# A change to a kernel

A Trainium2 kernel in raw Bass. Each change is traced through the code before it is run; then its result is given, and at the end why.

## The inputs

The reference program's inputs, by name, type and shape:

~~~text
L0_attn_x: float32 [1, 8192, 512]
L0_attn_in_proj_w: float32 [2, 2048, 512]
L0_attn_conv_w: float32 [2, 1024, 1, 4]
L0_attn_conv_b: float32 [2, 1024]
L0_attn_x_proj_w: float32 [2, 64, 1024]
L0_attn_dt_proj_w: float32 [2, 1024, 32]
L0_attn_dt_proj_b: float32 [2, 1024]
L0_attn_A_log: float32 [2, 1024, 16]
L0_attn_D: float32 [2, 1024]
L0_attn_out_proj_w: float32 [2, 512, 1024]
L0_ffn_ln_gamma: float32 [512]
L0_ffn_ln_beta: float32 [512]
L0_ffn_mu: float32 [512, 16, 16]
L0_ffn_scale: float32 [1]
L0_ffn_w1: float32 [16, 512, 128]
L0_ffn_b1: float32 [16, 128]
L0_ffn_w2: float32 [16, 128, 512]
L0_ffn_b2: float32 [16, 512]
~~~

## The kernel

This version passes the check below. Parts that the changes do not touch are left out, as marked.

~~~python
from contextlib import ExitStack
import concourse.bass as bass
from concourse import mybir
ALU = mybir.AluOpType
ACT = mybir.ActivationFunctionType
AX_X = mybir.AxisListType.X
F32 = mybir.dt.float32
P = 128
D_MODEL = 512
D_INNER = 1024
STATES = 16
TAPS = 4
RANK = 32
SEQ = 8192
LAYERS = 2
T = 512
J = T // P
NC = SEQ // T
KD = D_MODEL // P
NB = D_INNER // P
HB = NB // 2
GROUPS = 2 * STATES
SCANS = GROUPS * HB
XD = RANK + 2 * STATES
PAR = STATES + TAPS + 3
LN_EPS = 1e-5
NORM_EPS = 1e-12
EXPERTS = 16
SLOTS = 256
HID = 128
RING = 2
# ... lines 32 to 39 stand in the diff
PRODUCTS = {"delta": 1, "conv_half": KD, "conv": TAPS, "out": NB, "x_proj": NB, "delta_next": 1, "turn_c": 1, "gate": KD, "norm": 1}
# ... lines 41 to 51 stand in the diff
HEAD_EXP_AT = {51: ('exp', 1), 117: ('exp_next', 0)}
BFIRST_AT = 24
NORM_SLOTS = (10, 11, 13, 14, 20, 22, 25, 27, 28, 30, 31, 51, 52, 53, 56)
NORM_STEPS = [("sum", j) for j in range(J)] + [("mean", 0)] + [("square", j) for j in range(J)] + [("log", 0), ("rstd", 0)] + [
              ("scale", j) for j in range(J)]
NORM_AT = dict(zip(NORM_SLOTS, NORM_STEPS))
BIAS_AT = 22
# ... lines 59 to 67 stand in the diff
H_RING = 3
B_RING = 2
DEC_RING = 4
BU_RING = 3
def turn_tiles():
    order, carried = [[] for _ in range(SLOTS_BODY)], []
    for s in range(SLOTS_BODY):
        k, j = divmod(s - SUM_LAG, J)
        order[s].append(("state", (k - 1) % GROUPS, j))
        if k < 1:
            carried.append(order[s][-1])
        for hf in range(2):
            if s in Y_AT[hf]:
                order[s].append(("y", hf, Y_AT[hf].index(s)))
                if hf == 1:
# ... lines 83 to 89 stand in the diff
    room = [r + whole / (SLOTS_BODY - 3) for r in room]
    slot, left, end_of = 0, room[0], {}
    work, take = [[] for _ in range(SLOTS_BODY)], [[] for _ in range(2 * SLOTS_BODY)]
    for i, (kind, x, earliest) in enumerate(ORDER):
        if kind == "conv":
            earliest = max(earliest, end_of["conv_half", x] + CONV_LAG + TAKE_LATER.get(("conv_half", x), 0))
        if kind == "x_proj":
            earliest = end_of["conv", NB - 1] + TAKE_LATER.get(("conv", NB - 1), 0) + TAKE_LAG + SILU_LATER[1] + 4
        if kind in ("turn_c", "delta_next"):
            earliest = end_of["x_proj", 0] + XDBL_LAG + TAKE_LATER.get(("x_proj", 0), 0)
        slots = []
        for q in range(PRODUCTS[kind]):
            while left < WEIGHT.get(kind, 1.0) / 2 or slot < earliest:
                slot += 1
                left = min(left, 1.0) + room[slot]
            slots.append(slot)
            left -= WEIGHT.get(kind, 1.0)
        for at in sorted(set(slots)):
            lo = slots.index(at)
            work[at].append((kind, x, i, lo, lo + slots.count(at)))
        end = end_of[kind, x] = slots[-1]
        late = end + TAKE_LAG + TAKE_LATER.get((kind, x), 0)
        if kind == "conv_half":
            take[late - TAPS_LEAD].append(("taps", x, i))
        take[late].append((kind, x, i))
        if kind.startswith("delta") and x % 2 == 1:
            for q, part in enumerate(("exp", "ln")):
                take[late + 1 + q].append((part + kind[5:], x // 2, i))
        if kind == "conv" and x % HB == HB - 1:
            take[late + SILU_LATER[x // HB]].append(("silu_u", x // HB, i))
        if kind == "gate" and x % HB == HB - 1:
            take[late + SILU_LATER[2 + x // HB]].append(("silu_z", x // HB, i))
    return work, take, end_of
WORK, TAKE, END_OF = timetable()
def tiles(first, last, norms):
    kept = [i for i, (kind, _, _) in enumerate(ORDER)
# ... lines 126 to 140 stand in the diff
HALF_C = STATES // 2
C_AT = (108, 10)
class Turns:
    def __init__(self, order):
        self.order = order
        self.index = {t: i for i, t in enumerate(self.order)}
        self.by_dve, self.by_act, dve, act = {}, {}, 0, 0
        for t in self.order:
            self.by_dve[t], self.by_act[t] = dve, act
            if by_act(t):
                act += 1
            else:
                dve += 1
        self.n_dve, self.n_act = dve, act
        self.before, self.at_end = {}, [None] * TURNS
        for t in self.order:
            self.before[t], self.at_end[BANK[t]] = self.at_end[BANK[t]], t
# ... lines 158 to 170 stand in the diff
SUMS_FIRST = [op for op in SUMS if op not in SUMS_CARRIED]
EVERY = [tile for slot in TURN_AT for tile in slot]
# ... lines 173 to 178 stand in the diff
        self.layer = layer
        self.first, self.last = at_start and layer == 0, at_end and layer == LAYERS - 1
        self.enters, self.leaves = at_start and layer > 0, at_end and layer < LAYERS - 1
        self.layer_before = layer - self.enters
        self.layer_next = layer + self.leaves
        self.norms = norms
        self.place, self.n_tiles = tiles(self.first, self.last, norms)
        self.turns = FIRST_TURNS if self.first else END_TURNS if over else ALL_TURNS
        self.sums = SUMS_FIRST if self.first else SUMS_CARRIED if over else SUMS
    def has(self, what):
        return not (self.first and what in NOT_FIRST or self.last and what in NOT_LAST or what == "norm" and not self.norms)
def all_chunks(eng, run):
    for layer in range(LAYERS):
        start, end = layer * NC, layer * NC + NC - 1
        run(start, Kind(layer, at_start=True, norms=layer == 0))
        for G in range(start + 1, end):
            run(G, Kind(layer, norms=G + NORM_AHEAD < NC))
        run(end, Kind(layer, at_end=True))
PROJ_BASE = [PROJ_PROLOGUE]
all_chunks(None, lambda G, kind: PROJ_BASE.append(PROJ_BASE[G] + kind.n_tiles))
def proj_base(G, kind):
    return PROJ_BASE[G]
def turn_base(G, kind):
    return 0 if kind.first else G * TURN_TILES + (TURN_FIRST - TURN_TILES)
def dve_base(G, kind):
    return 0 if kind.first else G * ALL_TURNS.n_dve + (FIRST_TURNS.n_dve - ALL_TURNS.n_dve)
def act_base(G, kind):
    return 0 if kind.first else G * ALL_TURNS.n_act + (FIRST_TURNS.n_act - ALL_TURNS.n_act)
def sum_base(G, kind):
    return 0 if kind.first else G * len(SUMS) + (len(SUMS_FIRST) - len(SUMS))
def mamba_stack(nc, ctx, d, rstd, nmr):
# ... lines 210 to 220 left out
    neg_a = sb("neg_a", [P, STATES, NB])
# ... lines 222 to 224 left out
    ident = sb("ident_m", [P, P])
# ... lines 226 to 231 left out
    delta = sb("delta", [P, NB, T])
# ... lines 233 to 235 left out
    c_next = sb("c_next", [P, J, STATES])
    c_now = sb("c_now", [P, J, STATES])
# ... lines 238 to 240 left out
    h_last = sb("h_last", [P, GROUPS * HB])
    h_first = sb("h_first", [P, 2, STATES, HB])
    a_first = sb("a_first", [P, STATES, HB])
    b_first = sb("b_first", [P, STATES])
    prod = sb("prod", [P, 3, 2, HB * P])
    acc = sb("acc", [P, 2, J, HB * P])
# ... lines 247 to 292 left out
    turn_full = sem("turn_full")
    x_done = sem("x_done")
    v_done = sem("v_done")
    vsum_set = sem("vsum_set")
# ... lines 297 to 308 left out
    G_END = LAYERS * NC
# ... lines 310 to 313 left out
    def y_turned(G, kind, hf, b):
        if hf == 1:
            old = ("y", 0, b + 2) if b < 2 else ("y", 1, b - 2)
            behind = b < 2
        else:
            if b < 2 and kind.first:
                return None
            old, behind = ("y", 1, b + 2) if b < 2 else ("y", 0, b - 2), False
# ... lines 322 to 327 left out
    def _(sp):
# ... lines 329 to 335 left out
        def load_a(l):
            sp.dma_start(par[:, 0:STATES, :], d["par"][l, :, 0:STATES, :]).then_inc(a_weights_in, 16)
# ... lines 338 to 351 left out
        def load_x(dst, G, layer, done):
# ... lines 353 to 357 left out
            sp.dma_start(dst[:], d["xt"][bass.ds(G, 1)].rearrange("a p k t -> (a p) k t")).then_inc(done, 16)
# ... lines 359 to 361 left out
        def load_b(G, k):
            n = G * GROUPS + k
            sp.wait_ge(bu_set, G * PAIRS + (2 * (k - B_RING) + 2 + C_BU))
# ... lines 365 to 376 left out
        def load_u(G, kind, hf, b):
# ... lines 378 to 381 left out
            if free is not None:
                sp.wait_ge(turn_full, free)
            sp.dma_start(u_back[:, n % 2, :], d["u_rows"][X, :, hf * HB + b, :]).then_inc(uback_in[n % 2], 16)
        def body(G, kind, before_last=False):
# ... lines 386 to 436 left out
        for hf in range(2):
            store_u(0, hf)
        for layer in range(LAYERS):
            start, end = layer * NC, layer * NC + NC - 1
# ... lines 441 to 444 left out
            body(end, Kind(layer, at_end=True))
        for b in range(HB):
            load_u(G_END, Kind(LAYERS - 1, over=True), 1, b)
        sp.wait_ge(out_stored, 16 + LAYERS * NC * KD * 16)
    @block.tensor
    def _(pe):
        pe.wait_ge(ident_set, 2)
        def parts(out, operands, part, count):
            for n in range(*part):
                lhs, rhs = operands(n)
                mm = pe.matmul(out[0:lhs.shape[1], :], lhs, rhs, start=n == 0, stop=n == count - 1)
            if part[1] == count:
                mm.then_inc(proj_full, 1)
        def conv_half(out, X, layer, b, part):
# ... lines 459 to 465 left out
        def conv(out, X, b, part):
# ... lines 467 to 469 left out
        def x_proj(out, X, layer, part):
# ... lines 471 to 474 left out
        def gate(out, G, layer, b, part):
# ... lines 476 to 479 left out
        def out_proj(out, ydone, layer, o, part):
            if o == 0 and part[0] == 0:
                pe.wait_ge(out_weights_in, layer * 16 + 16)
                pe.wait_ge(x_done, ydone)
# ... lines 484 to 487 left out
        def turn_c(out, X):
            pe.wait_ge(xdbl_set, X + 1)
            for j in range(J):
                mm = pe.transpose(out[:, j * P:(j + 1) * P], xdbl[:, j * P:(j + 1) * P], ident[:])
            mm.then_inc(proj_full, 1)
# ... lines 493 to 499 left out
        def turn_bank(G, kind, tile):
            turns, dve, act = kind.turns, dve_base(G, kind), act_base(G, kind)
            user = turns.before[tile]
            if user is None and not kind.first:
                turns, dve, act = ALL_TURNS, dve - ALL_TURNS.n_dve, act - ALL_TURNS.n_act
                user = turns.at_end[BANK[tile]]
            if user is not None and by_act(user):
                pe.wait_ge(v_done, act + (turns.by_act[user] + 1 + C_PROD))
            if user is not None and not by_act(user):
                pe.wait_ge(x_done, dve + (turns.by_dve[user] + 1 + C_TURN))
            return turn[:, BANK[tile], :]
        def turn_states(out, G, k, j):
            if j == 0:
                pe.wait_ge(scanned, G * SLOTS_BODY + (HB * k + HB + C_SCAN))
# ... lines 514 to 527 stand in the diff
            what, x, j = tile
            out = turn_bank(G, kind, tile)
# ... lines 530 to 536 stand in the diff
            for j in range(J):
                mm = pe.transpose(out[:, j * P:(j + 1) * P], x_gate[:, j, k * P:(k + 1) * P], ident[:])
            mm.then_inc(proj_full, 1)
        def prologue_bank(n):
            if n >= RING:
                pe.wait_ge(proj_done, n + 1 - RING + C_PROJ)
            return proj[:, n % RING, :]
        X, n = 0, 0
        for k in range(KD):
            turn_rows(prologue_bank(n), 0, k)
            n += 1
        for b in range(NB):
            conv_half(prologue_bank(n), X, 0, b, (0, KD))
# ... lines 550 to 553 left out
        x_proj(prologue_bank(n), X, 0, (0, NB))
        n += 1
        turn_c(prologue_bank(n), X)
# ... lines 557 to 560 left out
        def body(G, kind):
            for s in range(SLOTS_BODY):
                for tile in TURN_AT[s]:
                    if tile in kind.turns.index:
                        turn_tile(G, kind, tile)
                for what, x, i, lo, hi in WORK[s]:
# ... lines 567 to 569 left out
                    if what == "delta":
                        delta_proj(out, G, kind.layer, x)
                    if what == "delta_next":
                        delta_proj(out, G + 1, kind.layer_next, x)
                    if what == "conv_half":
                        conv_half(out, G + 1, kind.layer_next, x, (lo, hi))
                    if what == "conv":
                        conv(out, G + 1, x, (lo, hi))
                    if what == "out":
                        ydone = dve_base(G, kind) + (kind.turns.by_dve["y", 1, HB - 1] + 1 + C_TURN)
                        out_proj(out, ydone, kind.layer_before, x, (lo, hi))
                    if what == "norm":
                        turn_rows(out, G + NORM_AHEAD, x)
                    if what == "x_proj":
                        x_proj(out, G + 1, kind.layer_next, (lo, hi))
                    if what == "turn_c":
                        turn_c(out, G + 1)
                    if what == "gate":
                        gate(out, G, kind.layer, x, (lo, hi))
        all_chunks(pe, body)
        end = Kind(LAYERS - 1, over=True)
        for tile in CARRIED:
            turn_tile(G_END, end, tile)
        done = proj_base(G_END - 1, end) + Kind(LAYERS - 1, at_end=True).n_tiles
        for o in range(KD):
            pe.wait_ge(proj_done, done + o + 1 - RING + C_PROJ)
            out_proj(proj[:, o % RING, :], dve_base(G_END, end) + END_TURNS.by_dve["y", 1, HB - 1] + 1 + C_TURN, LAYERS - 1, o, (0, NB))
    @block.scalar
    def _(act):
# ... lines 599 to 602 left out
        act.sem_inc(v_done, C_PROD)
# ... lines 604 to 608 left out
        def set_a(G, layer):
# ... lines 610 to 612 left out
            act.activation(neg_a[:], par[:, 0:STATES, :], ACT.Exp).then_inc(a_set, 1)
# ... lines 614 to 620 left out
        def set_d(G, kind, hf, b):
# ... lines 622 to 625 left out
            if free is not None:
                act.wait_ge(turn_full, free)
            act.activation(d_diag[:, n % 2, :], ident[:], ACT.Copy, scale=par[:, PAR - 1, hf * HB + b:hf * HB + b + 1]).then_inc(dd_set, 1)
# ... lines 629 to 634 left out
        def conv_half(src, freed, X, b):
# ... lines 636 to 642 left out
        def conv(src, X, b):
# ... lines 644 to 650 left out
        def x_proj(src, X):
# ... lines 652 to 656 left out
            act.dma_start(d["b_rows"][bass.ds(X, 1)].rearrange("a n t -> (a n) t"),
                          xdbl[RANK:RANK + STATES, :]).then_inc(b_stored, 16)
            act.dma_start(d["b_row_first"][X].rearrange("(n o) -> n o", o=1),
                          xdbl[RANK:RANK + STATES, 0:1]).then_inc(bfirst_stored, 16)
            act.copy(spare[:], src[:, 0:1]).then_inc(proj_done, 1)
        def turn_c(src, X):
            act.copy(c_next[:], src.rearrange("p (j r) -> p j r", j=J)[:, :, RANK + STATES:XD]).then_inc(proj_done, 1)
        def delta_parts(src, X, b):
            if b % HB == 0:
                act.wait_ge(bu_set, X * PAIRS + (b // HB * (PAIRS // 2) - PAIRS // 2 + C_BU))
            act.activation(w[:, b, :], src, ACT.Abs)
            act.activation(delta[:, b, :], src, ACT.Relu).then_inc(proj_done, 1)
        def softplus_exp(X, freed, pair):
            act.wait_ge(proj_done, freed)
            act.activation(w[:, 2 * pair:2 * pair + 2, :], w[:, 2 * pair:2 * pair + 2, :], ACT.Exp, scale=-1.0).then_inc(exp_set, 1)
        def softplus_ln(X, pair):
            act.wait_ge(exp_set, X * HB + (pair + 1))
            act.activation(w[:, 2 * pair:2 * pair + 2, :], w[:, 2 * pair:2 * pair + 2, :], ACT.Ln, bias=1.0).then_inc(softplus_set, 1)
        def gate(src, b):
# ... lines 676 to 685 left out
        def norm(X, what, j):
# ... lines 687 to 706 left out
            if what == "scale":
# ... lines 708 to 710 left out
                at = X * J + j
                ins = act.activation(x_gate[:, j, :], x_gate[:, j, :], ACT.Identity, scale=rstd[:, at:at + 1], bias=nmr[:, at:at + 1])
# ... lines 713 to 721 left out
        def decay_of(G, kind, k, b):
            hf, n = divmod(k, STATES)
# ... lines 724 to 727 left out
            act.activation(decay[:, (G * SLOTS_BODY + s) % DEC_RING, 1:T], delta[:, blk, 1:T], ACT.Exp,
                           scale=neg_a[:, n, blk:blk + 1]).then_inc(decay_set, 1)
        def head(G, p):
            k, pr = divmod(p, 2)
            hf, n = divmod(k, STATES)
            if p % (PAIRS // 2) == 0:
                act.wait_ge(hfirst_set, 2 * G + hf + 1)
            act.wait_ge(scanned, G * SLOTS_BODY + (2 * (p - BU_RING) + 2 + C_SCAN))
            act.copy(bu[:, (G * PAIRS + p) % BU_RING, :, 0], h_first[:, hf, n, 2 * pr:2 * pr + 2]).then_inc(head_set, 1)
        def first_exp(n):
            act.wait_ge(exponent_set, n + 1)
            act.activation(a_first[:], a_first[:], ACT.Exp).then_inc(afirst_set, 1)
        def product(G, kind, tile):
            _, k, j = tile
            q, n = k // 2, k % STATES
# ... lines 743 to 753 stand in the diff
            lo = part * HALF_C
            act.copy(c_now[:, :, lo:lo + HALF_C], c_next[:, :, lo:lo + HALF_C]).then_inc(c_set, 1)
        def save_last(G, k):
            act.wait_ge(scanned, G * SLOTS_BODY + (HB * k + HB + C_SCAN))
            act.copy(h_last[:, HB * k:HB * k + HB], h[:, (G * GROUPS + k) % H_RING, :, T - 1]).then_inc(hlast_set, 1)
        exp_tables()
        X, n = 0, 0
        clear_halo(0, C_PROJ)
        act.wait_ge(heads_zero, 1)
        def first_tile(n):
            act.wait_ge(proj_full, n + 1)
            return proj[:, n % RING, :]
        for slot in NORM_AT:
            norm(0, *NORM_AT[slot])
# ... lines 768 to 771 left out
        for b in range(NB):
            if b > 1:
                act.wait_ge(first_conv, b - 1)
            conv_half(first_tile(n), n + C_PROJ, X, b)
            n += 1
            for what, j in late[b * 2:b * 2 + 2]:
                norm(1, what, j)
# ... lines 779 to 782 left out
        for hf in range(2):
            act.wait_ge(first_conv, hf * HB + HB)
            silu_u(n + C_PROJ, hf)
        x_proj(first_tile(n), X)
        n += 1
        turn_c(first_tile(n), X)
# ... lines 789 to 795 left out
        for pair in range(HB // 2):
            softplus_exp(X, n + C_PROJ, pair)
            softplus_ln(X, pair)
        set_a(0, 0)
        def take_tiles(G, position, kind, now, behind):
            for what, x, i in TAKE[position]:
                if what.startswith("taps"):
                    if kind.has("conv_half"):
                        taps(kind.layer_next, x)
                    continue
                if not kind.has({"silu_u": "conv", "silu_z": "gate", "exp": "delta", "ln": "delta",
                                 "exp_next": "delta_next", "ln_next": "delta_next"}.get(what, what)):
                    continue
                place = kind.place[i] - (kind.n_tiles if behind else 0)
# ... lines 810 to 814 left out
                if what == "delta":
# ... lines 816 to 820 left out
                if what == "conv_half":
                    conv_half(src, freed, G + 1, x)
                if what == "conv":
                    conv(src, G + 1, x)
# ... lines 825 to 828 left out
                if what == "norm":
                    store_turned(src, G + NORM_AHEAD, x, freed + 1)
                if what == "x_proj":
                    x_proj(src, G + 1)
                if what == "turn_c":
                    turn_c(src, G + 1)
                if what == "delta_next":
# ... lines 836 to 840 left out
                if what == "gate":
                    gate(src, x)
                if what == "silu_z":
                    silu_z(freed + 1, x)
        def body(G, kind):
            if kind.enters:
                set_a(G, kind.layer)
            if kind.leaves:
                last_half = ORDER.index(("conv_half", NB - 1, 0))
                clear_halo(kind.layer + 1, proj_base(G - 1, Kind(kind.layer)) + (last_half + 1 + C_PROJ))
            for k in range(GROUPS):
                for b in range(HB):
# ... lines 853 to 857 left out
                    if s in HEAD_EXP_AT:
                        what, hf = HEAD_EXP_AT[s]
                        X = G + what.endswith("_next")
                        if X < G_END and X % NC > 0:
                            first_exp(heads_before(X, hf))
                    if b == 0 and k > 1:
                        save_last(G, k - 2)
                    if b == 0 and k < 2 and not kind.first:
                        save_last(G - 1, GROUPS + k - 2)
                    for tile in V_TAKE[s]:
                        if tile in kind.turns.index:
                            product(G, kind, tile)
# ... lines 870 to 882 stand in the diff
                        norm(G + NORM_AHEAD, *NORM_AT[s])
                    if not kind.first:
                        take_tiles(G - 1, SLOTS_BODY + s, Kind(kind.layer_before), (G, kind), True)
                    take_tiles(G, s, kind, (G, kind), False)
        all_chunks(act, body)
        last = Kind(LAYERS - 1, at_end=True)
        for position in range(SLOTS_BODY, 2 * SLOTS_BODY):
            take_tiles(G_END - 1, position, last, (G_END - 1, last), False)
        for tile in CARRIED:
            if by_act(tile):
                product(G_END, Kind(LAYERS - 1, over=True), tile)
        for b in range(HB):
            set_d(G_END, Kind(LAYERS - 1, over=True), 1, b)
        for o in range(KD):
            base = proj_base(G_END - 1, last) + last.n_tiles
            act.wait_ge(proj_full, base + o + 1)
            out_proj(proj[:, o % RING, :], base + o + 1 + C_PROJ, G_END - 1, o)
    @block.gpsimd
    def _(pool):
        pool.sem_inc(bu_set, C_BU)
        pool.sem_inc(w_set, C_W)
        pool.sem_inc(vsum_set, C_PROD)
# ... lines 905 to 913 left out
        pool.memset(ident[:], 0.0).then_inc(ident_set, 1)
        pool.wait_ge(ident_set, 1)
        pool.affine_select(out=ident[:], in_=ident[:], compare_op=ALU.not_equal, fill=1.0, base=0,
# ... lines 917 to 923 left out
        def sum_delta(X, pair):
            lo = 2 * pair
            pool.wait_ge(softplus_set, X * HB + (pair + 1))
            pool.tensor_tensor(delta[:, lo:lo + 2, :], delta[:, lo:lo + 2, :], w[:, lo:lo + 2, :], ALU.add).then_inc(delta_set, 1)
        def product(X, pair):
            lo = 2 * pair
            pool.wait_ge(delta_set, X * HB + (pair + 1))
            pool.wait_ge(u_set, X * 2 + (pair * 2 // HB + 1))
            pool.tensor_tensor(w[:, lo:lo + 2, :], delta[:, lo:lo + 2, :], u[:, lo:lo + 2, :], ALU.mult).then_inc(w_set, 2)
        def inputs(G, k, pr):
            hf, n = divmod(k, STATES)
            blk, s, g = hf * HB + 2 * pr, HB * k + 2 * pr, G * GROUPS + k
# ... lines 936 to 940 left out
            pool.tensor_tensor(bu[:, (G * PAIRS + s // 2) % BU_RING, :, 1:T], w[:, blk:blk + 2, 1:T],
                               b_rep[:, g % B_RING, 1:T].unsqueeze(1).to_broadcast([P, 2, T - 1]), ALU.mult).then_inc(bu_set, 1)
        def first_exponent(X, hf):
# ... lines 944 to 947 left out
            pool.tensor_tensor(a_first[:], neg_a[:, :, blks], delta[:, blks, 0].unsqueeze(1).to_broadcast([P, STATES, HB]),
                               ALU.mult).then_inc(exponent_set, 1)
        def first_state(X, hf):
# ... lines 951 to 953 left out
            if X > 0:
                pool.wait_ge(head_set, (X - 1) * PAIRS + (hf + 1) * (PAIRS // 2))
            pool.tensor_tensor(h_first[:, hf], w[:, blks, 0].unsqueeze(1).to_broadcast([P, STATES, HB]),
                               b_first[:].unsqueeze(2).to_broadcast([P, STATES, HB]), ALU.mult).then_inc(hfirst_set if fresh else first_step, 1)
            if not fresh:
                n = heads_before(X, hf)
                pool.wait_ge(afirst_set, n + 1)
                pool.wait_ge(hlast_set, (X - 1) * GROUPS + (hf + 1) * STATES + C_HS)
                pool.tensor_tensor(a_first[:], a_first[:], h_last[:, hf * STATES * HB:(hf + 1) * STATES * HB].rearrange("p (n b) -> p n b", b=HB),
                                   ALU.mult).then_inc(first_step, 1)
                pool.wait_ge(first_step, 2 * n + 2)
                pool.tensor_tensor(h_first[:, hf], h_first[:, hf], a_first[:], ALU.add).then_inc(hfirst_set, 1)
        def scaled(G, kind, tile, carried):
            turns, base = kind.turns, act_base(G, kind)
            if carried and tile not in CARRIED:
                turns, base = ALL_TURNS, base - ALL_TURNS.n_act
            return base + (turns.by_act[tile] + 1 + C_PROD)
        def add_pair(G, kind, op):
# ... lines 972 to 986 stand in the diff
        first_state(0, 0)
        def delta_w(G, what, pair):
            X = G + what.endswith("_next")
            if what.startswith("sum"):
                sum_delta(X, pair)
            else:
                product(X, pair)
        def body(G, kind):
            for p in range(PAIRS):
                what, pair = W_AT.get(p, ("", 0))
                if what and kind.has(what.replace("sum", "delta").replace("product", "delta")):
                    delta_w(G, what, pair)
                if p == BIAS_AT and kind.norms:
                    bias(G + NORM_AHEAD)
                if p in HEAD_AT:
                    what, hf = HEAD_AT[p]
                    X = G + what.endswith("_next")
                    if what.startswith("exponent") and X < G_END and X % NC > 0:
                        first_exponent(X, hf)
                    if what.startswith("state") and X < G_END:
                        first_state(X, hf)
# ... lines 1008 to 1024 stand in the diff
        dve.sem_inc(x_done, C_TURN)
        dve.wait_ge(zeros_set, 4)
        dve.memset(decay[:, :, 0:1], 0.0).then_inc(heads_zero, 1)
        def scan(G, kind, p):
            k, pr = divmod(p, 2)
            dve.wait_ge(decay_set, G * SLOTS_BODY + (2 * p + 2))
            dve.wait_ge(bu_set, G * PAIRS + (p + 1 + C_BU))
            dve.wait_ge(head_set, G * PAIRS + (p + 1))
            if pr == 0:
                dve.wait_ge(hlast_set, G * GROUPS + (k - H_RING + 1 + C_HS))
                old = "state", (k - H_RING) % GROUPS, J - 1
                if k >= H_RING or old in CARRIED and not kind.first:
                    dve.wait_ge(turn_full, turn_base(G, kind) + (kind.turns.index[old] + 1))
                elif not kind.first:
                    dve.wait_ge(turn_full, turn_base(G, kind) + (ALL_TURNS.index[old] + 1 - TURN_TILES))
            at = (G * SLOTS_BODY + 2 * p) % DEC_RING
            dve.tensor_tensor_scan(h[:, (G * GROUPS + k) % H_RING, 2 * pr:2 * pr + 2, :].rearrange("p b t -> p (b t)"),
                                   decay[:, at:at + 2, :].rearrange("p b t -> p (b t)"),
                                   bu[:, (G * PAIRS + p) % BU_RING, :, :].rearrange("p b t -> p (b t)"), 0.0,
                                   ALU.mult, ALU.add).then_inc(scanned, 2)
        def add_state(G, kind, k, j):
            tile = "state", k, j
            hf, n = divmod(k, STATES)
            i = kind.turns.index[tile]
            dve.wait_ge(turn_full, turn_base(G, kind) + (i + 1))
            scalar, src, out = c_now[:, j, n:n + 1], turn[:, BANK[tile], :], acc[:, hf, j, :]
            if k == 0 or k == HALF_C:
                dve.wait_ge(c_set, 2 * G + (k // HALF_C + 1))
            first, before = False, ("state", k - 1 - by_act(("state", k - 1, j)), j)
            if before[1] < hf * STATES:
                first = True
                old = "y", hf, HB - 1
                if hf == 1 and not kind.first:
                    dve.wait_ge(turn_full, turn_base(G, kind) + (kind.turns.index[old] + 1))
                if hf == 0 and not kind.first:
                    dve.wait_ge(turn_full, turn_base(G, kind) + (ALL_TURNS.index[old] + 1 - TURN_TILES))
            elif tile in CARRIED and before not in CARRIED:
                dve.wait_ge(x_done, dve_base(G, kind) + (ALL_TURNS.by_dve[before] + 1 + C_TURN - ALL_TURNS.n_dve))
            else:
                dve.wait_ge(x_done, dve_base(G, kind) + (kind.turns.by_dve[before] + 1 + C_TURN))
            if first:
                dve.tensor_scalar(out, src, scalar, None, ALU.mult).then_inc(x_done, 1)
            else:
                dve.scalar_tensor_tensor(out, src, scalar, out, ALU.mult, ALU.add).then_inc(x_done, 1)
        def gate_y(G, kind, tile):
            _, hf, b = tile
            i = kind.turns.index[tile]
            blk = hf * HB + b
            dve.wait_ge(turn_full, turn_base(G, kind) + (i + 1))
            dve.wait_ge(z_set, (G - (tile in CARRIED)) * 2 + (hf + 1 + C_Z))
            dve.tensor_tensor(zy[:, blk, :], turn[:, BANK[tile], :], zy[:, blk, :], ALU.mult).then_inc(x_done, 1)
        def body(G, kind):
            for s in range(SLOTS_BODY):
                if s % 2 == 0:
                    scan(G, kind, s // 2)
                for tile in TURN_AT[s]:
                    what, x, at = tile
                    if tile in kind.turns.index and what == "state" and not by_act(tile):
                        add_state(G, kind, x, at)
                    if tile in kind.turns.index and what == "y":
                        gate_y(G, kind, tile)
        dve.wait_ge(conv_weights_in, 32)
        for b in range(NB):
            dve.wait_ge(convin_set, b + 1 + C_XC)
            weight = [par[:, STATES + k, b:b + 1] for k in range(TAPS + 1)]
            dve.tensor_scalar(u[:, b, :], conv_in[:, b % 2, 0:T], weight[0], weight[TAPS], ALU.mult, ALU.add).then_inc(tap_set, 1)
            for k in range(1, TAPS):
                dve.wait_ge(tap_set, b * (TAPS - 1) + k)
                ins = dve.scalar_tensor_tensor(u[:, b, :], conv_in[:, b % 2, k:k + T], weight[k], u[:, b, :], ALU.mult, ALU.add)
# ... lines 1094 to 1098 left out
            if tile[0] == "state" and not by_act(tile):
# ... lines 1100 to 1118 left out
def build_identity(pool, ident, ident_set):
    pool.memset(ident[:], 0.0).then_inc(ident_set, 1)
# ... lines 1121 to 1135 left out
def moe_logits(nc, ctx, d, ident, rstd, shift, logits, run_top):
# ... lines 1137 to 1217 left out
    def _(dve):
        dve.wait_ge(munorm_ps, 1)
        dve.tensor_scalar(mu_norm[:], tl[:, 0, 0, :], TINY, None, ALU.max).then_inc(munorm_set, 1)
        def step(i, s, live):
# ... lines 1222 to 1228 left out
            if live[0]:
                dve.wait_ge(x_in[i % 3], i // 3 * 16 + 16)
                dve.wait_ge(m_in[s], i // 2 * 16 + 16)
                for j in range(J):
                    at = i * J + j
# ... lines 1234 to 1341 left out
    def _(pe):
        pe.wait_ge(const_set, 1)
        pe.wait_ge(sq_set, 1)
        for k in range(KD):
            mm = pe.matmul(tl[:, 0, 0, :], ones[:], mu_sq[:, k, :], start=k == 0, stop=k == KD - 1)
        mm.then_inc(munorm_ps, 1)
        pe.wait_ge(ident_set, 2)
        def squares(c, j):
# ... lines 1350 to 1353 left out
            for k in range(KD):
                mm = pe.matmul(ssq[:, j, :], xsq[:, c % 2, k, j * P:(j + 1) * P], ones[:], start=k == 0, stop=k == KD - 1)
            if j == J - 1:
                mm.then_inc(ssq_set, 1)
        def step(i, s, live):
# ... lines 1359 to 1361 left out
            for k in range(KD):
                if live[2]:
# ... lines 1364 to 1366 left out
                    for j in range(J):
                        mm = pe.transpose(tb[:, n % 3, j * P:(j + 1) * P], xh[:, s, j, k * P:(k + 1) * P], ident[:])
                    mm.then_inc(tb_set, 1)
                if live[3]:
                    squares(c - 1, k)
            if live[2]:
# ... lines 1373 to 1377 left out
                for j in range(J):
                    for k in range(KD):
                        mm = pe.matmul(tl[:, s, j, :], xnt[:, s, k, j * P:(j + 1) * P], mu[:, k, :], start=k == 0, stop=k == KD - 1)
                mm.then_inc(tl_set, 1)
        pipelined(pe, 3, step)
def moe_dispatch(nc, ctx, d, ident, logits, run_top, slot_out, den_sq, x1, x1_in):
# ... lines 1384 to 1405 left out
    sums = ps("sums", [P, 2, D_MODEL])
# ... lines 1407 to 1415 left out
    diff_set, e_set, summed, first_summed, e_added, den_set, rden_set = (
        sem(n) for n in ("diff_set", "e_set", "summed", "first_summed", "e_added", "den_set", "rden_set"))
# ... lines 1418 to 1423 left out
    def _(pool):
# ... lines 1425 to 1428 left out
        for c in range(NC):
            pool.wait_ge(e_added, c + 1)
            pool.wait_ge(e_set, c + 1)
            pool.tensor_tensor(e_sum[:], e_sum[:], e[:, c % 3], ALU.add).then_inc(e_added, 1)
        pool.wait_ge(e_added, NC + 1)
        pool.tensor_tensor(e_sum[:, 0:2], e_sum[:, 0:2], e_sum[:, 2:4], ALU.add).then_inc(e_added, 1)
    @block.sync
    def _(sp):
        for c in range(NC):
            if c > 1:
                sp.wait_ge(summed, c - 1)
# ... lines 1440 to 1457 left out
    def _(dve):
# ... lines 1459 to 1473 left out
        for c in range(NC):
            if c > 2:
                dve.wait_ge(summed, c - 2)
# ... lines 1477 to 1486 left out
        for h in range(2):
            if h == 0:
                dve.wait_ge(first_summed, 1)
            else:
                dve.wait_ge(summed, NC)
            dve.tensor_scalar(slot_in[:, h, :], sums[:, h, :], rden[:, h:h + 1], None, ALU.mult).then_inc(slot_set, 1)
# ... lines 1493 to 1499 left out
        for h in range(2):
            dve.wait_ge(out_ps, h + 1)
            dve.tensor_tensor(slot_out[:, h, :], sums[:, h, :], slot_out[:, h, :], ALU.add).then_inc(out_set, 1)
        dve.wait_ge(out_set, 2)
    @block.scalar
    def _(act):
        act.preload_act_table_set("natural_log_exp_and_others")
        for c in range(NC):
# ... lines 1508 to 1510 left out
            for j in range(J):
                at = c * J + j
# ... lines 1513 to 1528 left out
    def _(pe):
        pe.wait_ge(top_step, 2)
        for h in range(2):
            mm = pe.transpose(turn[:, h, 0:P], top[:, h * P:(h + 1) * P], ident[:])
        mm.then_inc(top_turned, 1)
# ... lines 1534 to 1539 left out
        for h in range(2):
            mm = pe.transpose(turn[:, h, P:2 * P], top_b[:, h, :], ident[:])
        mm.then_inc(toprep_ps, 1)
# ... lines 1543 to 1545 left out
        for c in range(NC - 1):
            pe.wait_ge(e_set, c + 1)
            pe.wait_ge(xh_in[c % 2], c // 2 * 16 + 16)
            for j in range(J):
                for h in range(2):
                    mm = sum_of(c, j, h)
            mm.then_inc(summed, 1)
        pe.wait_ge(e_added, NC + 2)
        for h in range(2):
            for j in range(2):
                mm = pe.matmul(hid[:, 3, h:h + 1], e_sum[:, j, h * P:(h + 1) * P], ones[:], start=j == 0, stop=j == 1)
        mm.then_inc(den_set, 1)
# ... lines 1558 to 1560 left out
        def turn_slots(h):
            pe.wait_ge(slot_set, h + 1)
            for k in range(KD):
                mm = pe.transpose(turn[:, h, k * P:(k + 1) * P], slot_in[:, h, k * P:(k + 1) * P], ident[:])
            mm.then_inc(slot_turned, 1)
        for j in range(J):
            mm = sum_of(c, j, 0)
        mm.then_inc(first_summed, 1)
        for j in range(J):
            mm = sum_of(c, j, 1)
            if j == 1:
                turn_slots(0)
        mm.then_inc(summed, 1)
        def first_layer(n):
# ... lines 1575 to 1582 left out
            for k in range(KD):
                mm = pe.matmul(hid[:, n % 4, 0:P], w1[:, k, n, :], slot_t[:, k, n // half * P:(n // half + 1) * P],
                               start=k == 0, stop=k == KD - 1)
            mm.then_inc(hid_ps, 1)
        def second_layer(n):
            pe.wait_ge(hid_set, n + 1)
            mm = pe.matmul(sums[:, n // half, :], hidden[:, n, :], w2[:, n, :], start=n % half == 0, stop=n % half == half - 1)
            if n % half == half - 1:
                mm.then_inc(out_ps, 1)
# ... lines 1592 to 1602 left out
def moe_combine(nc, ctx, d, ident, e, slot_out, den_sq, shift, x1, x1_in):
# ... lines 1604 to 1608 left out
    var, log, mul, add = (sb(n, [P, 2, J]) for n in ("var", "log", "mul", "add"))
# ... lines 1610 to 1617 left out
    H = J // 2
# ... lines 1619 to 1629 left out
    def _(dve):
        def variance(n):
            c, hf = divmod(n, 2)
            js, at = slice(hf * H, hf * H + H), c * J + hf * H
# ... lines 1634 to 1646 left out
            dve.tensor_tensor(var[:, c % 2, js], mv[:, js, 1], den_sq[:, at:at + H], ALU.add).then_inc(var_set, 1)
        def scaled(n):
            c, hf = divmod(n, 2)
            js, at = slice(hf * H, hf * H + H), c * J + hf * H
# ... lines 1651 to 1653 left out
            dve.scalar_tensor_tensor(add[:, c % 2, js], mv[:, js, 0], -1.0, mul[:, c % 2, js], ALU.mult, ALU.mult).then_inc(mean_set, 1)
# ... lines 1655 to 1664 left out
            dve.tensor_tensor(add[:, c % 2, js], add[:, c % 2, js], shift[:, at:at + H], ALU.add).then_inc(add_set, 1)
# ... lines 1666 to 1706 left out
    def _(pe):
        def turn_e(c):
            if c > 0:
                pe.wait_ge(et_set, c)
            for j in range(J):
                for h in range(2):
                    mm = pe.transpose(turn[:, h, j * P:(j + 1) * P], e[:, c * J + j, h * P:(h + 1) * P], ident[:])
            mm.then_inc(turned, 1)
        def mix_half(c, hf):
# ... lines 1716 to 1720 left out
            for j in range(H):
                for h in range(2):
                    mm = pe.matmul(mix[:, n % 3, j, :], et[:, c % 2, h, (hf * H + j) * P:(hf * H + j + 1) * P], slot_out[:, h, :],
                                   start=h == 0, stop=h == 1)
            mm.then_inc(mixed, 1)
# ... lines 1726 to 1732 left out
def build(nc, x, in_w, par, x_w, dt_w, out_w, mu, gamma_t, beta_t, scale, w1, b1, w2, b2, out):
# ... lines 1734 to 1739 left out
    with ExitStack() as whole:
# ... lines 1741 to 1746 left out
        ident = kept("ident_k", [P, P])
# ... lines 1748 to 1760 left out
def kernel(**inputs):
# ... lines 1762 to 1789 left out
    for name, v in arrays.items():
        v = _np.ascontiguousarray(v)
        ins[f"in_{name}_dram"] = v
        args.append(nc.dram_tensor(f"in_{name}_dram", v.shape, _mybir.dt.from_np(v.dtype), kind="ExternalInput").ap())
    args.append(nc.dram_tensor("out_0_dram", (SEQ, D_MODEL), F32, kind="ExternalOutput").ap())
# ... lines 1795 to 1797 left out
~~~

## The check

Each version is built for the chip and then run in the instruction-level simulator with its race detector on. The run must end, and the outputs must be finite and agree with the reference within bounds. A version can fail by a data race, a semaphore race, a deadlock, NaN or inf, wrong values, a read of memory that it has not written, or a refusal by the build. The simulator fills memory that was never written with NaN and refuses most reads of bytes that still belong to an earlier tile.

## Change 1, to the kernel above

~~~diff
--- before.py
+++ after.py
@@ -32,8 +32,8 @@
 ORDER = [('conv_half', 0, 0), ('conv_half', 1, 0), ('delta', 4, 0), ('conv', 0, 8), ('conv_half', 2, 0), ('delta',
          5, 0), ('conv', 1, 0), ('conv_half', 3, 0), ('delta', 6, 0), ('conv', 2, 0), ('delta', 7, 0), ('conv_half',
          4, 0), ('conv', 3, 0), ('conv_half', 5, 0), ('conv', 4, 0), ('conv_half', 6, 0), ('conv', 5, 0),
-         ('conv_half', 7, 0), ('conv', 6, 0), ('conv', 7, 0), ('norm', 0, 0), ('norm', 1, 0), ('out', 0, 0),
-         ('out', 1, 0), ('x_proj', 0, 0), ('norm', 2, 0), ('turn_c', 0, 0), ('delta_next', 0, 0),
+         ('conv_half', 7, 0), ('conv', 6, 0), ('conv', 7, 0), ('out', 0, 0), ('norm', 0, 0), ('out', 1, 0),
+         ('x_proj', 0, 0), ('norm', 1, 0), ('turn_c', 0, 0), ('delta_next', 0, 0), ('norm', 2, 0),
          ('delta_next', 1, 0), ('norm', 3, 0), ('out', 2, 0), ('delta_next', 2, 0), ('delta_next', 3, 4), ('out', 3, 0), ('gate', 0,
          4), ('gate', 1, 0), ('gate', 2, 0), ('gate', 3, 0), ('gate', 4, 0), ('gate', 5, 0), ('gate', 6, 0),
          ('gate', 7, 0)]
@@ -41,11 +41,10 @@
 SLOTS_BODY = GROUPS * HB
 PAIRS = SLOTS_BODY // 2
 TAKE_LAG, TAPS_LEAD, XDBL_LAG, CONV_LAG, PROD_LAG = 3, 2, 3, 3, 2
-TAKE_LATER = {('conv_half', 1): -1, ('conv_half', 2): -1, ('norm', 1): -1, ('out', 0): 1, ('gate', 0): 1, ('gate', 2): 2, ('turn_c', 0): -1, ('conv', 5): -1,
+TAKE_LATER = {('conv_half', 1): -1, ('conv_half', 2): -1, ('out', 0): -1, ('norm', 0): 1, ('gate', 0): 1, ('gate', 2): 2, ('turn_c', 0): -1, ('conv', 5): -1,
               ('delta', 5): -1}
-SILU_LATER = (6, 6, 4, 4)
-V_SUM_AT = (10, 10, 10, 10, 10, 10, 10, 9, 9, 9, 10, 10, 10, 10, 10, 9)
-JOIN_AT = (41, 72)
+SILU_LATER = (2, 2, 1, 0)
+V_SUM_AT = 9
 W_AT = {13: ('sum', 2), 16: ('product', 2), 20: ('sum', 3), 23: ('product', 3), 46: ('sum_next', 0), 49:
         ('product_next', 0), 52: ('sum_next', 1), 56: ('product_next', 1)}
 HEAD_AT = {24: ('exponent', 1), 28: ('state', 1), 54: ('exponent_next', 0), 60: ('state_next', 0)}
@@ -59,9 +58,9 @@
 NORM_AHEAD = 2
 NOT_FIRST = ("out",)
 NOT_LAST = ("conv_half", "conv", "x_proj", "delta_next", "turn_c")
-Y_AT = ((116, 118, 122, 124), (20, 28, 36, 44))
-DIAG_AT = {106: (0, 0), 110: (0, 1), 119: (0, 2), 121: (0, 3), 12: (1, 0), 17: (1, 1), 26: (1, 2), 34: (1, 3)}
-U_LOAD_AT = {25: [(0, 0)], 26: [(0, 1)], 30: [(0, 2)], 31: [(0, 3)], 3: [(1, 0)], 4: [(1, 1)], 7: [(1, 2)], 9: [(1, 3)]}
+Y_AT = ((116, 118, 121, 124), (16, 24, 32, 40))
+DIAG_AT = {104: (0, 0), 108: (0, 1), 119: (0, 2), 122: (0, 3), 9: (1, 0), 13: (1, 1), 22: (1, 2), 30: (1, 3)}
+U_LOAD_AT = {25: [(0, 0)], 26: [(0, 1)], 30: [(0, 2)], 31: [(0, 3)], 2: [(1, 0)], 3: [(1, 1)], 6: [(1, 2)], 8: [(1, 3)]}
 U_STORE_AT = {12: 0, 18: 1}
 TURNS = 2
 SUM_LAG = 1
@@ -83,7 +82,7 @@
                     carried.append(order[s][-1])
     return order, carried
 TURN_AT, CARRIED = turn_tiles()
-WEIGHT = {"x_proj": 1.1, "delta": 1.25, "delta_next": 1.25, "turn_c": 0.5, "norm": 0.5, "state": 0.55, "y": 1.6}
+WEIGHT = {"x_proj": 1.1, "delta": 1.25, "delta_next": 1.25, "turn_c": 0.5, "norm": 0.5, "state": 0.55, "y": 1.9}
 def timetable():
     room = [-sum(WEIGHT[tile[0]] for tile in tiles_at) for tiles_at in TURN_AT]
     whole = sum(PRODUCTS[kind] * WEIGHT.get(kind, 1.0) for kind, _, _ in ORDER) - sum(room)
@@ -126,15 +125,15 @@
             if not (first and kind in NOT_FIRST or last and kind in NOT_LAST or kind == "norm" and not norms)]
     return {i: n for n, i in enumerate(kept)}, len(kept)
 PROJ_PROLOGUE = NB + 1 + 1 + HB + NORM_AHEAD * KD
-V_AT = (0, 3)
+V_AT = (3, 0)
 HALF_Q = STATES // 2
-V_BUFFER = (0, 1, 2, 1, 2, 1, 2, 1, 2, 1, 0, 1, 0, 1, 0, 1)
+SPARE = 2
+V_BUFFER = tuple(q // HALF_Q if q % HALF_Q == 0 else SPARE for q in range(GROUPS // 2))
 def by_act(tile):
     return tile[0] == "state" and tile[2] == V_AT[tile[1] % 2]
 def emptied_before(q):
-    old = max(o for o in range(-len(V_BUFFER), q) if V_BUFFER[o] == V_BUFFER[q])
-    pair = old % len(V_BUFFER)
-    return ("join", pair // HALF_Q) if pair % HALF_Q == 0 else ("pair", pair), old < 0
+    old = q - 1 if (q - 1) % HALF_Q else q - 2
+    return "pair", old % (GROUPS // 2)
 V_TAKE = [[] for _ in range(SLOTS_BODY)]
 for slot, tiles_at in enumerate(TURN_AT):
     V_TAKE[min(slot + PROD_LAG, SLOTS_BODY - 1)].extend(tile for tile in tiles_at if by_act(tile))
@@ -158,13 +157,11 @@
 def sums():
     at, carried = [[] for _ in range(PAIRS)], []
     for q in range(GROUPS // 2):
-        mine = [(4 * q + V_SUM_AT[q], ("pair", q))] if q % HALF_Q else []
-        if q % HALF_Q == HALF_Q - 1:
-            mine.append((JOIN_AT[q // HALF_Q], ("join", q // HALF_Q)))
-        for p, op in mine:
-            at[p % PAIRS].append(op)
+        if q % HALF_Q:
+            p = 4 * q + V_SUM_AT
+            at[p % PAIRS].append(("pair", q))
             if p >= PAIRS:
-                carried.append(op)
+                carried.append(("pair", q))
     return at, carried
 SUM_AT, SUMS_CARRIED = sums()
 SUMS = [op for at in SUM_AT for op in at]
@@ -173,6 +170,7 @@
 BANK = {tile: i % TURNS for i, tile in enumerate(EVERY)}
 ALL_TURNS, FIRST_TURNS, END_TURNS = Turns(EVERY), Turns([tile for tile in EVERY if tile not in CARRIED]), Turns(CARRIED)
 TURN_TILES, TURN_FIRST = len(ALL_TURNS.order), len(FIRST_TURNS.order)
+LAST_Q = (HALF_Q - 1, 2 * HALF_Q - 1)
 C_SCAN, C_HS, C_BU, C_XC, C_Z, C_Y, C_W, C_PROJ, C_TURN, C_PROD, C_DEC = 8, H_RING, PAIRS, NB, 2, NB, NB, 8, 8, 8, SLOTS_BODY
 class Kind:
     def __init__(self, layer, at_start=False, at_end=False, over=False, norms=False):
@@ -514,14 +512,19 @@
             for b in range(HB):
                 mm = pe.transpose(out[:, b * P:(b + 1) * P], h[:, (G * GROUPS + k) % H_RING, b, j * P:(j + 1) * P], ident[:])
             mm.then_inc(turn_full, 1)
-        def turn_y(out, joined, X, hf, b):
+        def turn_y(out, added, summed, X, hf, b):
             n = y_number(X, hf, b)
             pe.wait_ge(dd_set, n + 1)
             pe.wait_ge(uback_in[n % 2], (n // 2 + 1) * 16)
             pe.matmul(out, d_diag[:, n % 2, :], u_back[:, n % 2, :], start=True, stop=False)
-            pe.wait_ge(vsum_set, joined)
+            pe.wait_ge(x_done, summed)
             for j in range(J):
-                mm = pe.matmul(out[:, j * P:(j + 1) * P], acc[:, hf, j, b * P:(b + 1) * P], ident[:], start=False, stop=j == J - 1,
+                pe.matmul(out[:, j * P:(j + 1) * P], acc[:, hf, j, b * P:(b + 1) * P], ident[:], start=False, stop=False,
+                          is_transpose=True)
+            pe.wait_ge(vsum_set, added)
+            for odd in range(2):
+                j = V_AT[odd]
+                mm = pe.matmul(out[:, j * P:(j + 1) * P], prod[:, hf, odd, b * P:(b + 1) * P], ident[:], start=False, stop=odd == 1,
                                is_transpose=True)
             mm.then_inc(turn_full, 1)
         def turn_tile(G, kind, tile):
@@ -530,7 +533,9 @@
             if what == "state":
                 turn_states(out, G - (tile in CARRIED), x, j)
             if what == "y":
-                turn_y(out, sum_base(G, kind) + (kind.sums.index(("join", x)) + 1 + C_PROD), G - x, x, j)
+                added = sum_base(G, kind) + (kind.sums.index(("pair", LAST_Q[x])) + 1 + C_PROD)
+                summed = dve_base(G, kind) + (kind.turns.by_dve["state", x * STATES + STATES - 1, J - 1] + 1 + C_TURN)
+                turn_y(out, added, summed, G - x, x, j)
         def turn_rows(out, X, k):
             if k == 0:
                 pe.wait_ge(rows_normed, X + 1)
@@ -743,11 +748,12 @@
             act.wait_ge(turn_full, turn_base(G, kind) + (kind.turns.index[tile] + 1))
             if k == 0 or k == HALF_C:
                 act.wait_ge(c_set, 2 * G + (k // HALF_C + 1))
-            emptied, in_last = emptied_before(q)
-            if k % 2 == 0 and not (kind.first and in_last):
-                behind = in_last and emptied not in SUMS_CARRIED
-                at = SUMS.index(emptied) - len(SUMS) if behind else kind.sums.index(emptied)
-                act.wait_ge(vsum_set, sum_base(G, kind) + (at + 1 + C_PROD))
+            if k % 2 == 0 and q % HALF_Q == 0 and not kind.first:
+                old = "y", q // HALF_Q, HB - 1
+                behind = TURN_TILES if q == 0 else 0
+                act.wait_ge(turn_full, turn_base(G, kind) + (ALL_TURNS.index[old] + 1 - behind))
+            if k % 2 == 0 and q % HALF_Q and not (kind.first and q == 1):
+                act.wait_ge(vsum_set, sum_base(G, kind) + (kind.sums.index(emptied_before(q)) + 1 + C_PROD))
             act.activation(prod[:, V_BUFFER[q], k % 2, :], turn[:, BANK[tile], :], ACT.Copy,
                            scale=c_now[:, j, n:n + 1]).then_inc(v_done, 1)
         def take_c(part):
@@ -870,13 +876,13 @@
                     if s in DIAG_AT and (DIAG_AT[s][0] == 0 or not kind.first):
                         set_d(G, kind, *DIAG_AT[s])
                     if s == C_AT[1] and not kind.first:
-                        act.wait_ge(x_done, dve_base(G, kind) + (kind.turns.by_dve["state", GROUPS - 1, 2] + 1 + C_TURN))
-                        act.wait_ge(v_done, act_base(G, kind) + (kind.turns.by_act["state", GROUPS - 1, 3] + 1 + C_PROD))
+                        act.wait_ge(x_done, dve_base(G, kind) + (kind.turns.by_dve["state", GROUPS - 1, 3] + 1 + C_TURN))
+                        act.wait_ge(v_done, act_base(G, kind) + (kind.turns.by_act["state", GROUPS - 1, 0] + 1 + C_PROD))
                         take_c(1)
                     if s == C_AT[0] and not kind.last:
-                        last = "state", STATES + HALF_C - 1, 2
+                        last = "state", STATES + HALF_C - 1, 3
                         act.wait_ge(x_done, dve_base(G, kind) + (kind.turns.by_dve[last] + 1 + C_TURN))
-                        act.wait_ge(v_done, act_base(G, kind) + (kind.turns.by_act["state", last[1], 3] + 1 + C_PROD))
+                        act.wait_ge(v_done, act_base(G, kind) + (kind.turns.by_act["state", last[1], 0] + 1 + C_PROD))
                         act.wait_ge(proj_done, proj_base(G, kind) + (kind.place[ORDER.index(("turn_c", 0, 0))] + 1 + C_PROJ))
                         take_c(0)
                     if kind.norms and s in NORM_AT:
@@ -972,15 +978,8 @@
             q, done = op[1], sum_base(G, kind) + kind.sums.index(op) + C_PROD
             pool.wait_ge(vsum_set, done)
             pool.wait_ge(v_done, scaled(G, kind, ("state", 2 * q + 1, V_AT[1]), op in SUMS_CARRIED))
-            total = prod[:, V_BUFFER[q - q % HALF_Q]]
-            pool.tensor_tensor(total, total, prod[:, V_BUFFER[q]], ALU.add).then_inc(vsum_set, 1)
-        def join(G, kind, op):
-            hf, done = op[1], sum_base(G, kind) + kind.sums.index(op) + C_PROD
-            pool.wait_ge(vsum_set, done)
-            last = "state", hf * STATES + STATES - 1, 2
-            pool.wait_ge(x_done, dve_base(G, kind) + (kind.turns.by_dve[last] + 1 + C_TURN))
-            both = acc[:, hf, V_AT[0]:V_AT[1] + 1:V_AT[1] - V_AT[0], :]
-            pool.tensor_tensor(both, both, prod[:, V_BUFFER[hf * HALF_Q]], ALU.add).then_inc(vsum_set, 1)
+            total = prod[:, q // HALF_Q]
+            pool.tensor_tensor(total, total, prod[:, SPARE], ALU.add).then_inc(vsum_set, 1)
         for pair in range(HB // 2):
             sum_delta(0, pair)
             product(0, pair)
@@ -1008,17 +1007,12 @@
                 k, pr = divmod(p, 2)
                 inputs(G, k, pr)
                 for op in SUM_AT[p]:
-                    if op in kind.sums and op[0] == "pair":
+                    if op in kind.sums:
                         add_pair(G, kind, op)
-                    if op in kind.sums and op[0] == "join":
-                        join(G, kind, op)
         all_chunks(pool, body)
         end = Kind(LAYERS - 1, over=True)
         for op in SUMS_CARRIED:
-            if op[0] == "pair":
-                add_pair(G_END, end, op)
-            else:
-                join(G_END, end, op)
+            add_pair(G_END, end, op)
     @block.vector
     def _(dve):
         dve.sem_inc(scanned, C_SCAN)
~~~

### Trace

1. The hunks in order.
   - `ORDER` moves norm and out tiles in the proj ring (2 banks).
   - `TAKE_LATER`, `SILU_LATER` and `V_SUM_AT` change, and `JOIN_AT` goes.
   - `Y_AT`, `DIAG_AT` and `U_LOAD_AT` shift.
   - The y weight becomes 1.9.
   - `V_AT` is swapped, `V_BUFFER` becomes totals 0 and 1 plus spare 2, and `emptied_before` is rewritten.
   - `sums()` drops joins, and `LAST_Q` is new.
   - `turn_y` adds `prod` on the tensor engine and waits on x_done and vsum_set.
   - `product` changes its waits.
   - The `C_AT` waits swap j.
   - The Pool sum targets `prod[:, q // HALF_Q]`, and the join goes.

2. Tile positions. State (k,j) sits at slot 4k+5+j. Slot 0 holds (30,3) and slots 1 to 4 hold (31,0..3). These five, with y half 1 at 16, 24, 32, 40, are carried. ACT now takes j=3 for even k and j=0 for odd k. Pair q is scaled at ACT slots 8q+10 and 8q+11.

3. Sum order. Pair q is added at p=4q+9. Pair 14 gives 65, so p=1 carried. Pair 15 gives 69, so p=5 carried. Pair 13 gives 61, not carried. `SUMS` is [14,15,1..7,9..13] and `SUMS_CARRIED` is [14,15]. For pair 14, tile (29,0) is not carried, so `scaled` subtracts `ALL_TURNS.n_act`. For pair 15, (31,0) is carried and uses this body's count. Both are right, also at G_END.

4. Spare buffer. Does a product overwrite `prod[:,2]` before Pool reads it? q=2 waits for pair 1 and q=9 for pair 7. q=1 gives q-2=-1, so pair 15, index 1 of this body. q=15 begins with carried (30,3) and waits for pair 14, index 0, also valid in the end list. Only q=1 of the first chunk skips, when nothing has used the buffer. Closed by `emptied_before(q)`.

5. Total buffers. q=0 writes `prod[:,0]` at ACT slot 10, after `turn_full` for y (0,3) of the previous body. For G=1 the target is FIRST + index + 1 - TURN_TILES, exact because the missing carried tiles all stand before y (0,3). The first chunk skips both, with no earlier reader. The odd k follows on the ACT queue and goes to the other half. Pool's later write to a total is behind v_done, hence behind the same wait.

6. Does `turn_y` read complete data under the right index? Even k stores half 0 and belongs to j=3; `V_AT[0]` is 3. Odd k stores half 1 and belongs to j=0; `V_AT[1]` is 0. `added` names pair 7 or 15, the last of its half. `summed` names (15,3) or (31,3); both are DVE tiles and the last of the half on that queue. ScalarE and VectorE queues are strict FIFO, as the Trainium skill's PSUM page says. END_TURNS holds (31,3), so the lookup works there.

7. PSUM accumulation. The diagonal matmul with start=True covers all 512 columns; the six transposes use start=False. The operands are F32. The skill's PSUM page limits never-accumulating transposes to 1- and 2-byte elements. Columns of j=0 and j=3 receive two transposes, giving acc plus prod. Stop falls on the last instruction, which increments turn_full. All outputs stay in the bank granted by `turn_bank`. Operands [P,128] in SBUF are legal.

8. DVE accumulation. For j=3, k=1: k-1=0 is by ACT, so before is -1 and `first` holds; k=17 gives 15, below 16, also first. For j=0, k=0 gives -2 and k=16 gives 14, both first. For carried (31,3), before is (29,3), not carried, handled by the minus n_dve branch. Each first waits for the y tile that read acc. Pool no longer writes acc, so removing the join leaves no unguarded writer.

9. c_now. Part 1 at slot 10 waits for (31,3) on DVE and (31,0) on ACT. k=31 and 23 are odd, so the keys name the last readers.

10. Can the tighter sum loop deadlock? ACT at slot 8q+18 waits for Pool p=4q+9.
   - q=1: Pool p=13 first runs `sum` 2, which needs ln of pair 2. The timetable gives whole=234.9, 1.879 per slot, room 1.329. conv_half 0 ends at 2, conv_half 1 at 5, delta 4 at 6, conv 0 at 9, conv_half 2 at 12, delta 5 at 13. Its take is 15, exp 16, ln 17, before 26.
   - `state` 1 at p=28 needs ACT slot 51. Pair 5 is p=29, awaited at ACT slot 58; pair 4, awaited at 50, is p=25, before it. Closed.
   - `state_next` at p=60 needs ACT 117; pair 13 at p=61 is awaited at 122.
   - delta 7 ends at 27, so ln is 32, before p=20 matters (ACT 42).

11. The proj ring. Continuing: conv 7 ends 57, out 0 63, norm 0 64, out 1 69, x_proj 76, norm 1 77, turn_c 79, delta_next 0 and norm 2 79, delta_next 1 80, norm 3 81, out 2 86, delta_next 2 and 3 at 87 and 88, out 3 94. Takes are 60, 65, 68, 72, 79, 80, 81, 82, 82, 83, 84, 89, 90, 91, 97: still in ring order. Does PE at slot 79 block ACT? norm 2 needs turn_c taken at ACT 81, whose products need turn tiles up to 79, issued before the work. At PE 80, delta_next 1 needs ACT 82, which needs tile (18,3) at 80, already issued. At 81, out 2 needs ACT 83, and tile (19,0) is issued. ln_next 0 is at 85 and ln_next 1 at 93, before p=46 and 52 bind ACT.

12. Late body. Gates start at 95 and end near 122, inside 128. y at 121 follows an ACT tile at 120: its bank frees at ACT 122, where the only PE requirement of `set_d` (0,3) is y (0,1) at 118. Tile 122 needs ACT 123. No cycle shows. Diagonals (1,2) at 22 and (1,3) at 30 wait for y at 16 and 24, which need Pool only to p=7 and p=11. u loads at k=6 and 8 hold back b rows for later k, needed by Pool from p=14 on, after both.

13. SILU offsets. silu_u falls at 40 and 62, after conv takes 38 and 60. x_proj starts no earlier than 66. silu_z of half 1 shares the slot of the last gate take but is appended after it and receives `freed + 1`. The insides of silu_u, store_turned and out_proj are left out; the printed calls still pass place-based counts.

14. Weighing. Every moved access found a matching wait, and the end pass resolves every index. The riskiest new access is PE reading `prod[:, hf, odd]` while ACT and Pool reuse it; it is closed by `pe.wait_ge(vsum_set, added)` and by ACT's turn_full wait at q=0 and q=8. The residual risk is timing cycles in unprinted waits. The forecast is that the version passes.

Verdict before the run: it passes the check (chance of passing: 85 in 100).

### Result

The version passed the check.

## Why change 1 passed

A near version deadlocked:

~~~text
DeadlockException: Deadlock detected!
simulate(): machine quiescent with 11 timeline(s) still parked — deadlock:
  Core 0: PE waits for ACT, ACT waits for PE.
  Core 0: PE is stuck at I-4951 (Matmult, kernel.py:453): proj_done (Sem124) is 88 and must be >= 89. ACT I-36761 (TensorCopy, kernel.py:688) would add 1, but comes 2 instructions after I-36758, where ACT is stuck; 1191 more instructions would add to it.
  Core 0: ACT is stuck at I-36758 (Activation, kernel.py:757): turn_full (Sem141) is 196 and must be >= 197. PE I-4957 (Matmult, kernel.py:513) would add 1, but comes 5 instructions after I-4951, where PE is stuck; 4155 more instructions would add to it.
[cut]
~~~

From that version to this one:

~~~diff
--- before.py
+++ after.py
@@ -42,5 +42,5 @@
 PAIRS = SLOTS_BODY // 2
 TAKE_LAG, TAPS_LEAD, XDBL_LAG, CONV_LAG, PROD_LAG = 3, 2, 3, 3, 2
-TAKE_LATER = {('conv_half', 1): -1, ('conv_half', 2): -1, ('out', 0): 1, ('norm', 0): 1, ('gate', 0): 1, ('gate', 2): 2, ('turn_c', 0): -1, ('conv', 5): -1,
+TAKE_LATER = {('conv_half', 1): -1, ('conv_half', 2): -1, ('out', 0): -1, ('norm', 0): 1, ('gate', 0): 1, ('gate', 2): 2, ('turn_c', 0): -1, ('conv', 5): -1,
               ('delta', 5): -1}
 SILU_LATER = (2, 2, 1, 0)
~~~

A place open to breaking is the two-bank proj ring around `('out', 0, 0), ('norm', 0, 0), ('out', 1, 0)`. With the printed weights, out 0 ends at slot 63 and norm 0 at 64. Out 1 also starts at 64, in out 0's bank.

In the near version `('out', 0): 1` puts out 0's take at 63+3+1 = 67. ACT runs `product` before `take_tiles` in a slot. At 67 that product needs tile (15,0), which PE issues only at slot 65, after the work of slot 64. PE is held in slot 64 by out 1, so neither moves.

The message fits chunk 1. Out 1 is tile 60+22 = 82 and needs proj_done 82+1-2+8 = 89. Tile (15,0) is turn_full 127+70 = 197. Both values are printed. The ring wait in the PE body is left out; its form is taken from the prologue's `n + 1 - RING + C_PROJ` and agrees with the 89.

`('out', 0): -1` puts the take at 65, before ACT needs tile (15,0) at 67, so the bank is freed. The rule comes from the code and the message: a take must not stand behind a product whose turn tile PE issues after the tile waiting for that bank. What a chip does with this version is not run.

The trace in hindsight. Steps 4 to 6 decided most of it: they close the spare, the totals and the reads of `prod` in `turn_y`. Step 11 lists the right takes (out 0 at 65, norm 0 at 68, out 1 at 72), but tests PE only at slots 79, 80 and 81. It omits slot 64, where out 1 needs out 0's bank and where the near version stopped, so that risk was left unclosed. The result settles, for the simulator, the timing cycles that step 14 left open. Step 13 rested partly on left-out bodies of `silu_u`, `store_turned` and `out_proj`, and step 12's claim about b rows from p=14 rested on left-out lines too.

To carry over. When `ORDER`, `TAKE_LATER` or the slots of the ACT products change, check for every proj tile that the take of the tile two places earlier comes before any ACT product whose turn tile PE issues after the waiting tile's slot.
